# A change to a kernel

A Trainium2 kernel in raw Bass. Each change is traced through the code before it is run; then its result is given, and at the end why.

## The inputs

From the reference program:

~~~python
kernel_name = 'mk_gnn_preln_d1_gnn_r32_1899c2'
_drawn_inputs = setup_inputs
def setup_inputs(seed: int=0):
    np.random.seed(seed)
    _w = jnp.asarray
    def _rec_inputs():
        import jax
        import jax.numpy as jnp
        _gk = jax.random.key(seed)
        x = -0.0006008 + 1.001 * jax.random.normal(jax.random.fold_in(_gk, 1), (3125, 256), jnp.float32)
        _s = jax.random.randint(jax.random.fold_in(_gk, 2), (25000,), 0, 3125, jnp.int32)
        _d = jax.random.randint(jax.random.fold_in(_gk, 3), (25000,), 0, 3125, jnp.int32)
        _loop = jnp.arange(3125, dtype=jnp.int32)
        src = jnp.concatenate([_s, _d, _loop])
        dst = jnp.concatenate([_d, _s, _loop])
        _o = jnp.argsort(dst, stable=True)
        src = src[_o]
        dst = dst[_o]
        edge_attr_16 = 0.000130101 + 1.00012 * jax.random.normal(jax.random.fold_in(_gk, 11), (53125, 16), jnp.float32)
        return (x, src, dst, edge_attr_16)
    x, src, dst, edge_attr_16 = _rec_inputs()
    def _L0_gnn_setup():
        import jax, jax.numpy as jnp
        import numpy as np
        N, NODE_DIM, EDGE_DIM, HIDDEN, E = (10000, 256, 16, 512, 10000)
        key = jax.random.key(seed)
        ks = jax.random.split(key, 12)
        def lin(kw, kb, fan_in, fan_out):
            bound = 1.0 / np.sqrt(fan_in)
            W = jax.random.uniform(kw, (fan_in, fan_out), jnp.float32, -bound, bound)
            b = jax.random.uniform(kb, (fan_out,), jnp.float32, -bound, bound)
            return (W, b)
        node_features = jax.random.normal(ks[0], (N, NODE_DIM), jnp.float32)
        edge_index = jax.random.randint(ks[1], (2, E), 0, N, jnp.int32)
        edge_features = jax.random.normal(ks[2], (E, EDGE_DIM), jnp.float32)
        mW1, mb1 = lin(ks[3], ks[4], 2 * NODE_DIM + EDGE_DIM, HIDDEN)
        mW2, mb2 = lin(ks[5], ks[6], HIDDEN, NODE_DIM)
        uW1, ub1 = lin(ks[7], ks[8], 2 * NODE_DIM, HIDDEN)
        uW2, ub2 = lin(ks[9], ks[10], HIDDEN, NODE_DIM)
        return {'node_features': node_features, 'edge_index': edge_index, 'edge_features': edge_features, 'mW1': mW1, 'mb1': mb1, 'mW2': mW2, 'mb2': mb2, 'uW1': uW1, 'ub1': ub1, 'uW2': uW2, 'ub2': ub2}
    _L0_gnn_all = _L0_gnn_setup()
    _L0_gnn_in = {k: v for k, v in _L0_gnn_all.items() if k in ('mW1', 'mb1', 'mW2', 'mb2', 'uW1', 'ub1', 'uW2', 'ub2')}
    del _L0_gnn_all
    return {'x': x, 'src': src, 'dst': dst, 'edge_attr_16': edge_attr_16, 'L0_gnn_mW1': _L0_gnn_in['mW1'], 'L0_gnn_mb1': _L0_gnn_in['mb1'], 'L0_gnn_mW2': _L0_gnn_in['mW2'], 'L0_gnn_mb2': _L0_gnn_in['mb2'], 'L0_gnn_uW1': _L0_gnn_in['uW1'], 'L0_gnn_ub1': _L0_gnn_in['ub1'], 'L0_gnn_uW2': _L0_gnn_in['uW2'], 'L0_gnn_ub2': _L0_gnn_in['ub2']}
def setup_inputs(seed=0):
    import zlib
    import numpy as np
    out = dict(_drawn_inputs(seed))
    spreads = {}
    factors = {'edge_attr_16': 3.414, 'L0_gnn_mb1': 4.067, 'L0_gnn_ub1': 8.0, 'L0_gnn_ub2': 3.476}
    for name, (base, spread) in spreads.items():
        noise = np.random.default_rng([zlib.crc32(name.encode()), seed]).standard_normal(out[name].shape)
        drawn = base * np.exp(spread * noise) if base else spread * noise
        out[name] = jnp.asarray(drawn.astype(out[name].dtype))
    for name, factor in factors.items():
        out[name] = (out[name] * factor).astype(out[name].dtype)
    return out
~~~

## The kernel

This version passes the check below. Parts that the changes do not touch are left out, as marked.

~~~python
import concourse.bass as bass
import numpy as np
from concourse import mybir
from contextlib import ExitStack
def gnn_layer_kernel(nc, x, src, dst, edge_attr, mW1, mb1, mW2, mb2, uW1, ub1, uW2, ub2, out):
    f32, f32r, bf16, i32 = mybir.dt.float32, mybir.dt.float32r, mybir.dt.bfloat16, mybir.dt.int32
    ALU = mybir.AluOpType
    ACT = mybir.ActivationFunctionType
    AX = mybir.AxisListType
    ds = bass.ds
    N, D = x.shape
    E, DE = edge_attr.shape
    H = mW1.shape[1]
    NP = 125
    NT = N // NP
    EC = E // NP
    KD = D // 128
    KH = H // 128
    PAIR = 256
    NPAIR = (E + NT * (PAIR - 1)) // PAIR
    NPAIR += -NPAIR % 4
    NTILE = 2 * NPAIR
    BC = EC // NT
    NSLOT = 8
    REC = 2 + NSLOT * DE // 2
    RING = 4
    AHEAD = 3
    FIRST = 3
    EPS = 1e-5
    ROUND = 12582912.0
    assert NP * NT == N and NP * EC == E and BC * NT == EC and NT % 2 == 1 and NPAIR % RING == 0
    records = nc.dram_tensor("records", (128 * NTILE, REC), f32).ap()
    B_dram = nc.dram_tensor("B_dram", (N, H), f32).ap()
    cnt_dram = nc.dram_tensor("cnt_dram", (NT, NP), f32).ap()
    U_dram = nc.dram_tensor("U_dram", (NT, 128, KH * NP), f32).ap()
    xh_dram = nc.dram_tensor("xh_dram", (NT, NP, D), f32).ap()
    ctx = ExitStack()
    with ctx:
        def sb(name, shape, dt=f32):
            return ctx.enter_context(nc.sbuf_tensor(name, shape, dt))
        def sem(name):
            return ctx.enter_context(nc.semaphore(name))
        def carver(flat):
            used = [0]
            def carve(rows, words):
                used[0] += words
                assert used[0] <= flat.shape[1]
                return flat[0:rows, used[0] - words:used[0]]
            return carve
# ... lines 50 to 56 left out
        iota1 = sb("iota1", [128, 128])
# ... lines 58 to 63 left out
        S = sb("S", [128, NT, H])
        S_flat = S[:, :, :].rearrange("p t w -> p (t w)")
        carve = carver(S_flat)
# ... lines 67 to 70 left out
        place_f = carve(NP, EC)
        local1 = carve(NP, EC)
        bucket = carve(NP, EC)
        small = carve(NP, 6 * NT).rearrange("p (k a) -> p k a", a=NT)
        small_i = carve(NP, NT).bitcast(i32)
        pair_iota = carve(1, NPAIR)
        bias1 = carve(1, 2 * H)
        bias_out = carve(1, D)
        ub2_rows = carve(NP, D)
        mb2_cols = carve(128, KD)
        before = carve(NP, NP)
        cnt_sb = carve(NP, NT)
        cntT_sb = carve(NT, NP)
        hot_n = carve(NP, 64).bitcast(bf16)
        hot_b = carve(NP, BC * NT // 2 + 1).bitcast(bf16)[:, 0:BC * NT].rearrange("p (c a) -> p c a", a=NT)
        we = [carve(DE, H)] + [carve(DE, H // 2).bitcast(bf16) for _ in range(3)]
        mid = sb("mid", [128, RING * 2 * H])
        g = mid[:, :].rearrange("p (r u h) -> p r u h", r=RING, u=2)
        carve = carver(mid[:, :])
        zero = carve(128, 8 * REC)
        recb_f = carve(NP, 2 * BC * REC)
        recb = recb_f.rearrange("p (r c w) -> p r c w", r=2, c=BC)
        recb_i = recb_f.bitcast(i32).rearrange("p (r c w) -> p r c w", r=2, c=BC)
        recb_bf = recb_f.bitcast(bf16).rearrange("p (r c w) -> p r c w", r=2, c=BC)
        row_i = carve(NP, 2 * BC).bitcast(i32).rearrange("p (r c) -> p r c", r=2)
        ea = carve(NP, 2 * BC * DE).rearrange("p (r c d) -> p r c d", r=2, c=BC)
        carve = carver(mid[:, :])
        S_t = carve(NP, H)
        ST = carve(128, KH * 128).rearrange("p (c n) -> p c n", n=128)
# ... lines 100 to 111 left out
        def sharing(name, *sets):
            for tensors in sets:
                with ExitStack() as one:
                    yield [one.enter_context(nc.sbuf_tensor(*t)) for t in tensors]
            sb(name, [128, max(sum(int(np.prod(shape[1:])) for _, shape, _ in tensors) for tensors in sets)])
        spare = NT * (H - EC)
        (run_t, hot_t), (A_hi, A_lo), (late1, late2) = sharing(
            "kept1", (("run_t", [NP, NT * H], f32), ("hot_t", [NP, NT * H], f32)),
            (("A_hi", [NP, NT, H], f32r), ("A_lo", [NP, NT, H], f32r)),
            (("late1", [128, NT * H], f32), ("late2", [128, NT * H], f32)))
        run_f, hot_f = run_t[:, spare:], hot_t[:, spare:]
        run = run_f.rearrange("p (a c) -> p a c", c=EC)
        hot = hot_f.rearrange("p (a c) -> p a c", c=EC)
        xh_all = late1[0:NP, 0:NT * D].rearrange("p (t d) -> p t d", d=D)
        cnt_rows = late2[:, 0:N]
        (tiles, m2T), (sel, selT, hid_hi, hid_lo) = sharing(
            "kept2", (("tiles", [128, 4 * H], f32), ("m2T", [128, KD, H], f32)),
            (("sel", [128, RING, 2, 128], f32r), ("selT", [128, 2, 2, 128], f32r),
             ("hid_hi", [128, 2, H], f32r), ("hid_lo", [128, 2, H], f32r)))
        B_sb = tiles[0:NP, 0:H]
        U_sb = tiles[:, H:H + KH * NP]
        w_agg = tiles[:, 0:KD * H].rearrange("p (k h) -> p k h", k=KD)
        w_msg2 = tiles[:, KD * H:4 * H].rearrange("p (k d) -> p k d", d=D)
        ps = ctx.enter_context(nc.psum_tensor("ps", [128, 8, 512], f32))
        z_ps = ps[:, 0:2, :]
        S_ps = [ps[0:NP, 2 + b, :] for b in range(2)]
        tr_ps = [ps[:, 6 + b, :].bitcast(bf16).rearrange("p (k n) -> p k n", n=128) for b in range(2)]
        ids_loaded, x_loaded, w_loaded, we_loaded = sem("ids_loaded"), sem("x_loaded"), sem("w_loaded"), sem("we_loaded")
        we_split, we_placed, w3_loaded = sem("we_split"), sem("we_placed"), sem("w3_loaded")
        ea_loaded = [sem(f"ea_loaded{r}") for r in range(2)]
        zero_set, zeroed, iota_set, const_set = sem("zero_set"), sem("zeroed"), sem("iota_set"), sem("const_set")
        chain = sem("chain")
        counts_set, counts_summed, order_done = sem("counts_set"), sem("counts_summed"), sem("order_done")
        hot_b_set, hot_n_set, hot_used, cnt_stored = sem("hot_b_set"), sem("hot_n_set"), sem("hot_used"), sem("cnt_stored")
        e1_set, r1_set, e2_set, rec_built = sem("e1_set"), sem("r1_set"), sem("e2_set"), sem("rec_built")
        scattered = [sem(f"scattered{r}") for r in range(2)]
        norm_step, std_set, h_set, xh_set = sem("norm_step"), sem("std_set"), sem("h_set"), sem("xh_set")
        hT_done, B_done, A_done, U_done = sem("hT_done"), sem("B_done"), sem("A_done"), sem("U_done")
        hT_set, B_set, A_hi_set, A_lo_set, U_set = (sem("hT_set"), sem("B_set"), sem("A_hi_set"), sem("A_lo_set"),
                                                    sem("U_set"))
        B_stored, U_stored, xh_stored, S_zeroed = sem("B_stored"), sem("U_stored"), sem("xh_stored"), sem("S_zeroed")
        rec_loaded = [sem(f"rec_loaded{r}") for r in range(RING)]
        gathered = [[sem(f"gathered{r}_{u}") for u in range(2)] for r in range(RING)]
        sel_set, selb_set, transposed, lhs_set = sem("sel_set"), sem("selb_set"), sem("transposed"), sem("lhs_set")
        lo_set = sem("lo_set")
        z_done, z_summed, hid_set, pair_done, S_added = (sem("z_done"), sem("z_summed"), sem("hid_set"),
                                                         sem("pair_done"), sem("S_added"))
        xh_loaded = sem("xh_loaded")
# ... lines 160 to 168 left out
        def wait(eng, s, n):
            if isinstance(n, int):
                if n > 0:
                    eng.wait_ge(s, n)
            else:
                eng.wait_ge(s, n)
                if eng in nop_engines:
                    eng.nop(nofuse=True)
        def over_blocks(eng, step):
            for t in range(3):
                step(t, t % 2, t // 2)
            with eng.Fori(1, NT // 2 - 1) as i:
                step(2 * i + 1, 1, i)
                step(2 * i + 2, 0, i + 1)
            for t in range(NT - 2, NT):
                step(t, t % 2, t // 2)
        def over_pairs(eng, step):
            for j in range(RING):
                step(j, j, 0)
            with eng.Fori(1, NPAIR // RING - 1) as i:
                for s in range(RING):
                    step(RING * i + s, s, i)
            for j in range(NPAIR - RING, NPAIR):
                step(j, j % RING, j // RING)
        def is_last(j, n):
            return isinstance(j, int) and j >= n
        @block.sync
        def _(sp):
            nop_engines.append(sp)
            sp.dma_start(src_i, src.rearrange("(p c) -> p c", c=EC)).then_inc(ids_loaded, 16)
            sp.dma_start(dst_i, dst.rearrange("(p c) -> p c", c=EC)).then_inc(ids_loaded, 16)
            sp.wait_ge(zero_set, 1)
            sp.dma_start(records.rearrange("(p b c) w -> p b (c w)", p=128, c=8),
# ... lines 202 to 204 left out
            def load_edges(t, r, n):
                wait(sp, rec_built, t - 1)
                sp.dma_start(ea[:, r, :, :].rearrange("p c d -> p (c d)"),
                             ea_v[:, ds(t, 1), :].rearrange("p b w -> p (b w)")).then_inc(ea_loaded[r], 16)
                if isinstance(t, int) and t == 1:
                    sp.dma_start(x_all, x.rearrange("(t p) d -> p t d", p=NP)).then_inc(x_loaded, 16)
                    for w, m in ((w_src, mW1[0:D, :]), (w_dst, mW1[D:2 * D, :]), (w_node[:, :, :], uW1[0:D, :])):
                        sp.dma_start(w, m.rearrange("(k p) h -> p k h", p=128)).then_inc(w_loaded, 16)
                    for row, b in ((bias1[:, 0:H], mb1), (bias1[:, H:2 * H], ub1), (bias_out, ub2)):
                        sp.dma_start(row, b.rearrange("(o h) -> o h", o=1)).then_inc(w_loaded, 16)
                    for k in range(KD):
                        sp.dma_start(mb2_cols[:, k:k + 1], mb2[k * 128:(k + 1) * 128].rearrange("(p o) -> p o", o=1)
                                     ).then_inc(w_loaded, 16)
                    sp.dma_start(we[0], mW1[2 * D:2 * D + DE, :]).then_inc(we_loaded, 16)
                if isinstance(t, int) and t == 2:
                    sp.wait_ge(we_split, 1)
                    for k in range(NSLOT):
                        sp.dma_start(w_edge[k * DE:(k + 1) * DE, :], we[1 + k % 3]).then_inc(we_placed, 16)
            over_blocks(sp, load_edges)
            sp.wait_ge(U_done, NT)
            sp.wait_ge(B_stored, 16 * NT)
            sp.wait_ge(U_stored, 16 * NT)
            for w, m in ((w_agg, uW1[D:2 * D, :]), (w_msg2, mW2), (w_out, uW2)):
                sp.dma_start(w, m.rearrange("(k p) h -> p k h", p=128)).then_inc(w3_loaded, 16)
            sp.wait_ge(cntT_set, 1)
            sp.dma_start(cnt_dram[:, :], cntT_sb).then_inc(cnt_stored, 16)
            for r in range(2):
                sp.wait_ge(scattered[r], 16 * BC * (NT // 2 + 1 - r))
            rec_v = records.rearrange("(p c) w -> p (c w)", c=NTILE)
            def load_records(j, s, n):
                wait(sp, transposed, j - RING + 1)
                wait(sp, z_summed, 2 * (j - RING + 1))
                sp.dma_start(rec[:, s * 2 * REC:(s + 1) * 2 * REC],
                             rec_v[:, ds(2 * REC * j, 2 * REC)]).then_inc(rec_loaded[s], 16)
            over_pairs(sp, load_records)
            sp.wait_ge(z_done, 2 * NPAIR)
            sp.wait_ge(xh_stored, 16)
            sp.dma_start(xh_all, xh_dram.rearrange("t p d -> p t d")).then_inc(xh_loaded, 16)
            sp.wait_ge(cnt_stored, 16)
            sp.dma_start(cnt_rows, cnt_dram.rearrange("(o t) p -> o (t p)", o=1).to_broadcast([128, N])
                         ).then_inc(xh_loaded, 16)
            sp.wait_ge(hid_set, 2 * NPAIR)
            sp.wait_ge(lo_set, NPAIR)
            def load_U(t, r, n):
                wait(sp, o_done, t - 1)
                sp.dma_start(U_t[:, r, :], U_dram[ds(t, 1), :, :].rearrange("t p n -> p (t n)")).then_inc(U_loaded[r], 16)
            over_blocks(sp, load_U)
        @block.gpsimd
        def _(pool):
            nop_engines.append(pool)
            nc.gpsimd.memset(zero, 0.0).then_inc(zero_set, 1)
            for out_ap, pattern, base, mult in ((iota1[:, :], [[1, 128]], 1, 0), (part1[:, :], [[0, 1]], 1, 1),
                                                (pair_iota, [[1, NPAIR]], 0, 0)):
                nc.gpsimd.iota(out_ap, pattern=pattern, base=base, channel_multiplier=mult,
                               allow_small_or_imprecise_dtypes=True).then_inc(iota_set, 1)
            pool.wait_ge(zeroed, 16)
            def scatter(t, r, n):
                wait(pool, rec_built, t + 1)
                for k in range(BC):
                    nc.gpsimd.indirect_dma_start(
                        records[:, :], bass.IndirectOffsetOnAxis(ap=row_i[:, r, k:k + 1], axis=0),
                        recb[:, r, k, :], None).then_inc(scattered[r], 16)
            over_blocks(pool, scatter)
            for r in range(2):
                pool.wait_ge(scattered[r], 16 * BC * (NT // 2 + 1 - r))
            pool.wait_ge(B_stored, 16 * NT)
            def gather(j, s, n):
                wait(pool, rec_loaded[s], 16 * n + 16)
                for u in range(2):
                    wait(pool, hid_set, 2 * (j - RING) + u + 1)
                    if u == 1:
                        wait(pool, lo_set, j - RING + 1)
                    nc.gpsimd.indirect_dma_start(
                        g[:, s, u, :], None, B_dram[:, :],
                        bass.IndirectOffsetOnAxis(ap=rec_i[:, s, u, 0:1], axis=0)).then_inc(gathered[s][u], 16)
            over_pairs(pool, gather)
        @block.scalar
        def _(act):
            a = nc.scalar
            act.wait_ge(const_set, 1)
            act.wait_ge(zeroed, 16)
            def step(t, r, n):
                slots = recb_bf[:, r, :, 4:].rearrange("p c (k d) -> p c k d", d=DE)
                e = ea[:, r, :, :].rearrange("p c (o d) -> p c o d", o=1).to_broadcast([NP, BC, 3, DE])
                wait(act, ea_loaded[r], 16 * n + 16)
                wait(act, scattered[r], 16 * BC * n)
                a.copy(slots[:, :, 0:3, :], e).then_inc(e1_set, 1)
                wait(act, r1_set, t + 1)
                a.copy(slots[:, :, 3:6, :], e).then_inc(e2_set, 1)
                wait(act, norm_step, 3 * t + 2)
                a.activation(stat[:, 8:9], stat[:, 7:8], ACT.Sqrt, bias=epsc[0:NP, :]).then_inc(std_set, 1)
                wait(act, hT_done, t + 1)
                wait(act, U_done, t)
                a.copy(hT[:, :, 0:NP], ps[:, 0, 0:KD * 128].rearrange("p (k n) -> p k n", n=128)[:, :, 0:NP]
                       ).then_inc(hT_set, 1)
                wait(act, B_done, t + 1)
                wait(act, B_stored, 16 * t)
                a.copy(B_sb, ps[0:NP, 1, :]).then_inc(B_set, 1)
                wait(act, B_set, t + 1)
                act.dma_start(B_dram.rearrange("(t p) h -> p t h", p=NP)[:, ds(t, 1), :],
                              B_sb.rearrange("p (t h) -> p t h", t=1)).then_inc(B_stored, 16)
                wait(act, A_done, t + 1)
                a.copy(A_hi[:, ds(t, 1), :], ps[0:NP, 2:3, :]).then_inc(A_hi_set, 1)
                wait(act, U_done, t + 1)
                wait(act, U_stored, 16 * t)
                a.copy(U_sb, ps[:, 3, 0:KH * NP]).then_inc(U_set, 1)
                wait(act, U_set, t + 1)
                act.dma_start(U_dram[ds(t, 1), :, :].rearrange("t p n -> p (t n)"), U_sb).then_inc(U_stored, 16)
            over_blocks(act, step)
            act.wait_ge(xh_set, 2 * NT)
            act.dma_start(xh_dram.rearrange("t p d -> p t d"), x_all).then_inc(xh_stored, 16)
            act.wait_ge(m2T_done, 1)
            for k in range(KD):
                last = a.copy(m2T[:, k, :], ps[:, 4 + k, :])
            last.then_inc(m2T_set, 1)
            for c in range(KH):
                act.wait_ge(upd_done, c + 1)
                last = a.copy(w_upd[:, c, :], ps[:, c, :])
            a.copy(q_upd[:, :], ps[:, 6, 0:KH]).then_inc(upd_set, 1)
            def to_bf16(j, b):
                wait(act, sel_set, j + 1)
                wait(act, transposed, j - 1)
                a.copy(selb[:, b, :, :], sel[:, to_bf16.slot, :, :].bitcast(f32)).then_inc(selb_set, 1)
                to_bf16.slot = (to_bf16.slot + 1) % RING
            def evacuate(j, b):
                wait(act, transposed, j + 1)
                wait(act, z_done, 2 * (j - 1))
                a.copy(selT[:, b, :, :], tr_ps[b][:, 0:2, :])
                a.copy(eT[:, b, :, :], tr_ps[b][:, 2:4, :]).then_inc(lhs_set, 1)
            def pair(j, s, n):
                wait(act, z_summed, 2 * j + 1)
                wait(act, pair_done, j - 1)
                a.activation(hid[:, s % 2, :], g[:, s, 0, :], ACT.Relu).then_inc(hid_set, 1)
                if not is_last(j, NPAIR - 1):
                    evacuate(j + 1, (s + 1) % 2)
                wait(act, z_summed, 2 * j + 2)
                a.activation(hid_hi[:, s % 2, :], g[:, s, 1, :], ACT.Relu).then_inc(hid_set, 1)
                if not is_last(j, NPAIR - 2):
                    to_bf16(j + 2, s % 2)
            to_bf16.slot = 0
            to_bf16(0, 0)
            to_bf16(1, 1)
            evacuate(0, 0)
            over_pairs(act, pair)
            def evacuate_sums(t):
                wait(act, ST_done, t + 1)
                wait(act, u_done, t)
                a.copy(ST[:, :, 0:NP], ps[:, 0, :].rearrange("p (c n) -> p c n", n=128)[:, :, 0:NP]).then_inc(ST_set, 1)
            def store(t):
                wait(act, o_set, t + 1)
                act.dma_start(out.rearrange("(t p) d -> p t d", p=NP)[:, ds(t, 1), :],
                              o_sb.rearrange("p (t d) -> p t d", t=1)).then_inc(o_stored, 16)
            def finish(t, r, n):
                if not is_last(t, NT - 1):
                    evacuate_sums(t + 1)
                wait(act, u_summed, t + 1)
                a.activation(U_t[:, r, :], U_t[:, r, :], ACT.Relu).then_inc(u_set, 1)
                if not (isinstance(t, int) and t == 0):
                    store(t - 1)
# ... lines 364 to 368 left out
        def _(dve):
            v = nc.vector
            steps = [0]
            def link(ins):
                steps[0] += 1
                ins.then_inc(chain, 1)
                dve.wait_ge(chain, steps[0])
# ... lines 376 to 394 left out
            link(v.tensor_scalar_add(local1, local1, 1.0))
            v.scalar_tensor_tensor(local1, bucket, -float(NP), local1, ALU.mult, ALU.add).then_inc(const_set, 1)
            dve.wait_ge(counts_summed, 1)
            tot_ps, bef_ps = ps[0:NP, 0, 0:NT], ps[0:NP, 1, 0:NT]
# ... lines 399 to 405 left out
            link(v.tensor_tensor(base[:, 1:NT], base[:, 1:NT], cum[:, 0:NT - 1], ALU.subtract))
            def places(c0, c1):
                c, w = slice(c0, c1), c1 - c0
                link(v.tensor_tensor(run[:, :, c], run[:, :, c],
                                     base.rearrange("p (a o) -> p a o", o=1).to_broadcast([NP, NT, w]), ALU.add))
                link(v.tensor_tensor(run[:, :, c], run[:, :, c], hot[:, :, c], ALU.mult))
                link(v.tensor_reduce(place_f[:, c], run[:, :, c].rearrange("p a c -> p c a"), AX.X, ALU.add))
                link(v.tensor_copy(src_i[:, c], place_f[:, c]))
                link(v.tensor_scalar(place[:, c], src_i[:, c], 127, None, ALU.bitwise_and))
                link(v.tensor_scalar(src_i[:, c], src_i[:, c], 7, None, ALU.logical_shift_right))
                link(v.scalar_tensor_tensor(place[:, c], place[:, c], float(NTILE), src_i[:, c], ALU.mult, ALU.add))
            places(0, FIRST * BC)
            dve.wait_ge(zeroed, 16)
            def between():
                places(FIRST * BC, EC)
                pb_tmp = run_f[0:1, 0:(NT - 1) * NPAIR].rearrange("p (a j) -> p a j", j=NPAIR)
                link(v.tensor_tensor(
                    pb_tmp, ends[0:1, 0:NT - 1].rearrange("p (a o) -> p a o", o=1).to_broadcast([1, NT - 1, NPAIR]),
                    pair_iota.rearrange("p (o j) -> p o j", o=1).to_broadcast([1, NT - 1, NPAIR]), ALU.is_le))
                link(v.tensor_reduce(place_f[0:1, 0:NPAIR], pb_tmp.rearrange("p a j -> p j a"), AX.X, ALU.add))
                v.tensor_copy(pair_bucket[:, :], place_f[0:1, 0:NPAIR]).then_inc(order_done, 1)
                dve.wait_ge(order_done, 1)
                dve.wait_ge(we_loaded, 16)
                link(v.tensor_copy(we[1], we[0]))
                link(v.tensor_tensor(we[0], we[0], we[1], ALU.subtract))
                link(v.tensor_copy(we[2], we[0]))
                v.tensor_tensor(we[3], we[0], we[2], ALU.subtract).then_inc(we_split, 1)
            def step(t, r, n):
                if isinstance(t, int) and t == FIRST - 1:
                    between()
                slots = recb_bf[:, r, :, 4:].rearrange("p c (k d) -> p c k d", d=DE)
                e = ea[:, r, :, :]
                wait(dve, scattered[r], 16 * BC * n)
                cols = ds(BC * t, BC)
                v.tensor_copy(recb_i[:, r, :, 0], dst_i[:, cols])
                v.tensor_copy(recb[:, r, :, 1], local1[:, cols])
                v.tensor_copy(row_i[:, r, :], place[:, cols])
                wait(dve, e1_set, t + 1)
                v.tensor_tensor(e, e, slots[:, :, 0, :], ALU.subtract).then_inc(r1_set, 1)
                wait(dve, e2_set, t + 1)
                v.tensor_tensor(
                    slots[:, :, 6:8, :], e.rearrange("p c (o d) -> p c o d", o=1).to_broadcast([NP, BC, 2, DE]),
                    slots[:, :, 3:4, :].to_broadcast([NP, BC, 2, DE]), ALU.subtract).then_inc(rec_built, 1)
                if isinstance(t, int) and t == 0:
                    dve.wait_ge(x_loaded, 16)
                    dve.wait_ge(ub2_done, 1)
                    link(v.tensor_copy(ub2_rows, ps[0:NP, 7, 0:D]))
                xt = x_all[:, ds(t, 1), :].rearrange("p t d -> p (t d)")
                v.bn_stats(stat[:, 0:6], xt).then_inc(norm_step, 1)
                wait(dve, norm_step, 3 * t + 1)
                dve.nop(nofuse=True)
                v.bn_aggr(stat[:, 6:8], stat[:, 0:6]).then_inc(norm_step, 1)
                wait(dve, std_set, t + 1)
                v.reciprocal(stat[:, 9:10], stat[:, 8:9]).then_inc(norm_step, 1)
                wait(dve, norm_step, 3 * t + 3)
                wait(dve, hT_done, t)
                v.tensor_scalar(h_t, xt, stat[:, 6:7], stat[:, 9:10], ALU.subtract, ALU.mult).then_inc(h_set, 1)
                wait(dve, h_set, 2 * t + 1)
                v.tensor_scalar_max(h_t, h_t, 0.0).then_inc(h_set, 1)
                wait(dve, h_set, 2 * t + 2)
                v.tensor_tensor(xt, xt, h_t, ALU.add).then_inc(xh_set, 1)
                wait(dve, xh_set, 2 * t + 1)
                v.tensor_tensor(xt, xt, ub2_rows, ALU.add).then_inc(xh_set, 1)
                wait(dve, hot_used, BC * t)
                v.tensor_tensor(hot_b, bucket[:, cols].rearrange("p (c o) -> p c o", o=1).to_broadcast([NP, BC, NT]),
                                cols0.rearrange("p (o a) -> p o a", o=1).to_broadcast([NP, BC, NT]),
                                ALU.is_equal).then_inc(hot_b_set, 1)
                for k in range(BC):
                    wait(dve, hot_used, BC * t + k)
                    v.tensor_scalar(hot_n[:, :], iota1[0:NP, :], recb[:, r, k, 1:2], None, ALU.is_equal
                                    ).then_inc(hot_n_set, 1)
                wait(dve, A_hi_set, t + 1)
                v.tensor_tensor(A_lo[:, ds(t, 1), :], ps[0:NP, 2:3, :], A_hi[:, ds(t, 1), :].bitcast(f32),
                                ALU.subtract).then_inc(A_lo_set, 1)
            over_blocks(dve, step)
            dve.wait_ge(hot_used, BC * NT)
            v.tensor_copy(cnt_sb, ps[0:NP, 5, 0:NT]).then_inc(cnt_set, 1)
            dve.wait_ge(cntT_done, 1)
            v.tensor_copy(cntT_sb, ps[0:NT, 4, 0:NP]).then_inc(cntT_set, 1)
            dve.wait_ge(xh_stored, 16)
            dve.wait_ge(cnt_stored, 16)
            dve.wait_ge(U_done, NT)
            dve.wait_ge(upd_set, 1)
            dve.wait_ge(we_placed, 16 * NSLOT)
            for r in range(2):
                dve.wait_ge(scattered[r], 16 * BC * (NT // 2 + 1 - r))
            def one_hots(j, s, n):
                wait(dve, rec_loaded[s], 16 * n + 16)
                wait(dve, pair_done, j - RING + 1)
                v.tensor_tensor(sel[:, s, :, :], iota1[:, :].rearrange("p (o n) -> p o n", o=1).to_broadcast([128, 2, 128]),
                                rec_f[:, s, :, 1:2].to_broadcast([128, 2, 128]), ALU.is_equal).then_inc(sel_set, 1)
            def add_sums(j, s):
                k = v.value_load(pair_bucket[0:1, ds(j, 1)], min_val=0, max_val=NT - 1)
                row = S[0:NP, ds(k, 1), :].rearrange("p t w -> p (t w)")
                wait(dve, pair_done, j + 1)
                wait(dve, S_added, j)
                v.tensor_tensor(row, row, S_ps[s % 2], ALU.add).then_inc(S_added, 1)
            def pair(j, s, n):
                for u in range(2):
                    wait(dve, gathered[s][u], 16 * n + 16)
                    wait(dve, z_done, 2 * j + u + 1)
                    v.tensor_tensor(g[:, s, u, :], z_ps[:, u, :], g[:, s, u, :], ALU.add).then_inc(z_summed, 1)
                if not (isinstance(j, int) and j == 0):
                    add_sums(j - 1, (s - 1) % RING)
                if not is_last(j, NPAIR - AHEAD):
                    one_hots(j + AHEAD, (s + AHEAD) % RING, n + (s + AHEAD) // RING)
                wait(dve, hid_set, 2 * j + 2)
                v.scalar_tensor_tensor(hid_lo[:, s % 2, :], g[:, s, 1, :], 0.0, hid_hi[:, s % 2, :].bitcast(f32),
                                       ALU.max, ALU.subtract).then_inc(lo_set, 1)
# ... lines 515 to 519 left out
            add_sums(NPAIR - 1, RING - 1)
            dve.wait_ge(S_added, NPAIR)
            dve.wait_ge(hid_set, 2 * NPAIR)
            dve.wait_ge(lo_set, NPAIR)
            def stage(t):
                wait(dve, ST_done, t)
                v.tensor_copy(S_t, S[0:NP, ds(t, 1), :].rearrange("p t w -> p (t w)")).then_inc(S_t_set, 1)
            def output(t):
                wait(dve, o_done, t + 1)
                wait(dve, o_stored, 16 * t)
                v.tensor_tensor(o_sb, ps[0:NP, 4, 0:D], xh_all[:, ds(t, 1), :].rearrange("p t d -> p (t d)"),
                                ALU.add).then_inc(o_set, 1)
            def finish(t, r, n):
# ... lines 533 to 535 left out
                for c in range(KH):
                    U = U_t[:, r, c * NP:(c + 1) * NP]
                    last = v.scalar_tensor_tensor(U, cnt_rows[:, ds(NP * t, NP)], q_upd[:, c:c + 1], U,
                                                  ALU.mult, ALU.add)
                last.then_inc(node_step, 1)
                wait(dve, node_step, t + 1)
                wait(dve, u_done, t + 1)
# ... lines 543 to 550 left out
        def _(pe):
# ... lines 552 to 554 left out
            mm(ps[0:NP, 0, 0:NT], ones[0:NP, 0:NP], cnt, start=True, stop=True)
            mm(ps[0:NP, 1, 0:NT], before, cnt, start=True, stop=True).then_inc(counts_summed, 1)
            pe.wait_ge(const_set, 1)
            pe.wait_ge(w_loaded, 16 * (6 + KD))
            mm(ps[0:NP, 7, 0:D], ones[0:1, 0:NP], bias_out, start=True, stop=True).then_inc(ub2_done, 1)
            def step(t, r, n):
                wait(pe, h_set, 2 * t + 2)
                wait(pe, hT_set, t)
                for k in range(KD):
                    last = nc.tensor.transpose(ps[:, 0, k * 128:k * 128 + NP], h_t[:, k * 128:(k + 1) * 128],
                                               ident[0:NP, 0:NP])
                last.then_inc(hT_done, 1)
                wait(pe, hT_set, t + 1)
                wait(pe, B_set, t)
                for k in range(KD):
                    last = mm(ps[0:NP, 1, :], hT[:, k, 0:NP], w_dst[:, k, :], start=k == 0, stop=k == KD - 1)
                last.then_inc(B_done, 1)
                wait(pe, A_lo_set, t)
                for k in range(KD):
                    mm(ps[0:NP, 2, :], hT[:, k, 0:NP], w_src[:, k, :], start=k == 0, stop=False)
                mm(ps[0:NP, 2, :], ones[0:1, 0:NP], bias1[:, 0:H], start=False, stop=True).then_inc(A_done, 1)
                wait(pe, U_set, t)
                for c in range(KH):
                    o = ps[:, 3, c * NP:(c + 1) * NP]
                    for k in range(KD):
                        mm(o, w_node[:, k, c * 128:(c + 1) * 128], hT[:, k, 0:NP], start=k == 0, stop=False)
                    last = mm(o, bias1[:, H + c * 128:H + (c + 1) * 128], ones[0:1, 0:NP], start=False, stop=True)
                last.then_inc(U_done, 1)
                wait(pe, hot_b_set, t + 1)
                for k in range(BC):
                    wait(pe, hot_n_set, BC * t + k + 1)
                    first = isinstance(t, int) and t == 0 and k == 0
                    last = is_last(t, NT - 1) and k == BC - 1
                    mm(ps[0:NP, 5, 0:NT], hot_n[:, 0:NP], hot_b[:, k, :], start=first, stop=last,
                       skip_group_check=True).then_inc(hot_used, 1)
            over_blocks(pe, step)
            pe.wait_ge(we_placed, 16 * NSLOT)
            pe.wait_ge(order_done, 1)
            pe.wait_ge(cnt_set, 1)
            nc.tensor.transpose(ps[0:NT, 4, 0:NP], cnt_sb, ident[0:NP, 0:NP]).then_inc(cntT_done, 1)
            pe.wait_ge(w3_loaded, 48)
            pe.wait_ge(B_set, NT)
            pe.wait_ge(A_lo_set, NT)
            pe.wait_ge(U_set, NT)
            pe.wait_ge(cntT_set, 1)
            for k in range(KD):
                for c in range(KH):
                    last = nc.tensor.transpose(ps[:, 4 + k, c * 128:(c + 1) * 128],
                                               w_msg2[:, c, k * 128:(k + 1) * 128], ident[:, :])
            last.then_inc(m2T_done, 1)
            for c in range(KH):
                for k in range(KD):
# ... lines 607 to 609 left out
            for c in range(KH):
                for k in range(KD):
                    last = mm(ps[:, c, :], m2T[:, k, c * 128:(c + 1) * 128], w_agg[:, k, :],
                              start=k == 0, stop=k == KD - 1)
                last.then_inc(upd_done, 1)
            pe.wait_ge(upd_set, 1)
            def transposes(j, s):
                wait(pe, selb_set, j + 1)
                wait(pe, lhs_set, j - 1)
                for u in range(2):
                    nc.tensor.transpose(tr_ps[s % 2][:, u, :], selb[:, s % 2, u, :], identb[:, :])
                    last = nc.tensor.transpose(tr_ps[s % 2][:, 2 + u, :], rec_bf[:, s, u, 4:], identb[:, :])
                last.then_inc(transposed, 1)
            def pre_relu(j, s, u, k):
                wait(pe, lhs_set, j + 1)
                wait(pe, z_summed, 2 * (j - 1) + u + 1)
                b = s % 2
                for n, part in enumerate((A_hi, A_lo)):
                    mm(z_ps[:, u, :], selT[0:NP, b, u, :], part[:, ds(k, 1), :].rearrange("p t h -> p (t h)"),
                       start=n == 0, stop=False)
                mm(z_ps[:, u, :], eT[:, b, u, :], w_edge[:, :], start=False, stop=True).then_inc(z_done, 1)
            def sums(j, s, u):
                wait(pe, hid_set, 2 * j + u + 1)
                b = s % 2
                if u == 0:
                    wait(pe, S_added, j - 1)
                    mm(S_ps[b], sel[:, s, 0, 0:NP].bitcast(f32), hid[:, b, :], start=True, stop=False)
                else:
                    wait(pe, lo_set, j + 1)
                    mm(S_ps[b], sel[:, s, 1, 0:NP], hid_hi[:, b, :], start=False, stop=False)
                    mm(S_ps[b], sel[:, s, 1, 0:NP], hid_lo[:, b, :], start=False, stop=True).then_inc(pair_done, 1)
            def pair(j, s, n):
                first = isinstance(j, int) and j == 0
                k = nc.tensor.value_load(pair_bucket[0:1, ds(j, 1)], min_val=0, max_val=NT - 1)
                pre_relu(j, s, 0, k)
                if not is_last(j, NPAIR - 1):
                    transposes(j + 1, (s + 1) % RING)
                if not first:
                    sums(j - 1, (s - 1) % RING, 0)
                pre_relu(j, s, 1, k)
                if not first:
                    sums(j - 1, (s - 1) % RING, 1)
# ... lines 652 to 655 left out
            def transpose_sums(t):
                wait(pe, S_t_set, t + 1)
                wait(pe, ST_set, t)
                for c in range(KH):
                    last = nc.tensor.transpose(ps[:, 0, c * 128:c * 128 + NP], S_t[:, c * 128:(c + 1) * 128],
                                               ident[0:NP, 0:NP])
                last.then_inc(ST_done, 1)
            def output(t, r):
                wait(pe, u_set, t + 1)
                wait(pe, o_set, t)
                for c in range(KH):
                    last = mm(ps[0:NP, 4, 0:D], U_t[:, r, c * NP:(c + 1) * NP], w_out[:, c, :],
                              start=c == 0, stop=c == KH - 1)
                last.then_inc(o_done, 1)
            def finish(t, r, n):
                wait(pe, ST_set, t + 1)
                wait(pe, u_summed, t)
                for c in range(KH):
                    for k in range(KH):
                        last = mm(ps[:, 3, c * NP:(c + 1) * NP], w_upd[:, k, c * 128:(c + 1) * 128], ST[:, k, 0:NP],
                                  start=k == 0, stop=k == KH - 1)
                last.then_inc(u_done, 1)
                if not is_last(t, NT - 1):
                    transpose_sums(t + 1)
                if not (isinstance(t, int) and t == 0):
                    output(t - 1, 1 - r)
# ... lines 682 to 684 left out
_INS = ['x', 'src', 'dst', 'edge_attr_16', 'L0_gnn_mW1', 'L0_gnn_mb1', 'L0_gnn_mW2', 'L0_gnn_mb2', 'L0_gnn_uW1',
        'L0_gnn_ub1', 'L0_gnn_uW2', 'L0_gnn_ub2']
def kernel(**inputs):
# ... lines 688 to 693 left out
    for name in _INS:
        a = _np.ascontiguousarray(inputs[name])
        arrays[f"in_{name}_dram"] = a
        args.append(nc.dram_tensor(f"in_{name}_dram", a.shape, _mybir.dt.from_np(a.dtype), kind="ExternalInput").ap())
    shape = inputs['x'].shape
    args.append(nc.dram_tensor("out_dram", shape, _mybir.dt.float32, kind="ExternalOutput").ap())
# ... lines 700 to 703 left out
~~~

## The check

Each version is built for the chip and then run in the instruction-level simulator with its race detector on. The run must end, and the outputs must be finite and agree with the reference within bounds. A version can fail by a data race, a semaphore race, a deadlock, NaN or inf, wrong values, a read of memory that it has not written, or a refusal by the build. The simulator fills memory that was never written with NaN and refuses most reads of bytes that still belong to an earlier tile.

## Change 1, to the kernel above

~~~diff
--- before.py
+++ after.py
@@ -25,7 +25,7 @@
     REC = 2 + NSLOT * DE // 2
     RING = 4
     AHEAD = 3
-    FIRST = 3
+    FIRST, HALF = 3, 12
     EPS = 1e-5
     ROUND = 12582912.0
     assert NP * NT == N and NP * EC == E and BC * NT == EC and NT % 2 == 1 and NPAIR % RING == 0
@@ -81,7 +81,6 @@
         before = carve(NP, NP)
         cnt_sb = carve(NP, NT)
         cntT_sb = carve(NT, NP)
-        hot_n = carve(NP, 64).bitcast(bf16)
         hot_b = carve(NP, BC * NT // 2 + 1).bitcast(bf16)[:, 0:BC * NT].rearrange("p (c a) -> p c a", a=NT)
         we = [carve(DE, H)] + [carve(DE, H // 2).bitcast(bf16) for _ in range(3)]
         mid = sb("mid", [128, RING * 2 * H])
@@ -124,14 +123,17 @@
         hot = hot_f.rearrange("p (a c) -> p a c", c=EC)
         xh_all = late1[0:NP, 0:NT * D].rearrange("p (t d) -> p t d", d=D)
         cnt_rows = late2[:, 0:N]
-        (tiles, m2T), (sel, selT, hid_hi, hid_lo) = sharing(
-            "kept2", (("tiles", [128, 4 * H], f32), ("m2T", [128, KD, H], f32)),
+        (tiles,), (sel, selT, hid_hi, hid_lo) = sharing(
+            "kept2", (("tiles", [128, (4 + KD) * H], f32),),
             (("sel", [128, RING, 2, 128], f32r), ("selT", [128, 2, 2, 128], f32r),
              ("hid_hi", [128, 2, H], f32r), ("hid_lo", [128, 2, H], f32r)))
         B_sb = tiles[0:NP, 0:H]
         U_sb = tiles[:, H:H + KH * NP]
+        hot_n = tiles[0:NP, 2 * H:2 * H + (BC * NP + 1) // 2].bitcast(bf16)[:, 0:BC * NP].rearrange(
+            "p (c n) -> p c n", n=NP)
         w_agg = tiles[:, 0:KD * H].rearrange("p (k h) -> p k h", k=KD)
         w_msg2 = tiles[:, KD * H:4 * H].rearrange("p (k d) -> p k d", d=D)
+        m2T = tiles[:, 4 * H:].rearrange("p (k h) -> p k h", k=KD)
         ps = ctx.enter_context(nc.psum_tensor("ps", [128, 8, 512], f32))
         z_ps = ps[:, 0:2, :]
         S_ps = [ps[0:NP, 2 + b, :] for b in range(2)]
@@ -142,7 +144,7 @@
         zero_set, zeroed, iota_set, const_set = sem("zero_set"), sem("zeroed"), sem("iota_set"), sem("const_set")
         chain = sem("chain")
         counts_set, counts_summed, order_done = sem("counts_set"), sem("counts_summed"), sem("order_done")
-        hot_b_set, hot_n_set, hot_used, cnt_stored = sem("hot_b_set"), sem("hot_n_set"), sem("hot_used"), sem("cnt_stored")
+        hot_set, hot_used, cnt_stored = sem("hot_set"), sem("hot_used"), sem("cnt_stored")
         e1_set, r1_set, e2_set, rec_built = sem("e1_set"), sem("r1_set"), sem("e2_set"), sem("rec_built")
         scattered = [sem(f"scattered{r}") for r in range(2)]
         norm_step, std_set, h_set, xh_set = sem("norm_step"), sem("std_set"), sem("h_set"), sem("xh_set")
@@ -224,6 +226,7 @@
             sp.wait_ge(U_done, NT)
             sp.wait_ge(B_stored, 16 * NT)
             sp.wait_ge(U_stored, 16 * NT)
+            sp.wait_ge(hot_used, NT)
             for w, m in ((w_agg, uW1[D:2 * D, :]), (w_msg2, mW2), (w_out, uW2)):
                 sp.dma_start(w, m.rearrange("(k p) h -> p k h", p=128)).then_inc(w3_loaded, 16)
             sp.wait_ge(cntT_set, 1)
@@ -283,7 +286,7 @@
             a = nc.scalar
             act.wait_ge(const_set, 1)
             act.wait_ge(zeroed, 16)
-            def step(t, r, n):
+            def build(t, r, n):
                 slots = recb_bf[:, r, :, 4:].rearrange("p c (k d) -> p c k d", d=DE)
                 e = ea[:, r, :, :].rearrange("p c (o d) -> p c o d", o=1).to_broadcast([NP, BC, 3, DE])
                 wait(act, ea_loaded[r], 16 * n + 16)
@@ -291,6 +294,9 @@
                 a.copy(slots[:, :, 0:3, :], e).then_inc(e1_set, 1)
                 wait(act, r1_set, t + 1)
                 a.copy(slots[:, :, 3:6, :], e).then_inc(e2_set, 1)
+            def step(t, r, n):
+                if not is_last(t, NT - 1):
+                    build(t + 1, 1 - r, n + r)
                 wait(act, norm_step, 3 * t + 2)
                 a.activation(stat[:, 8:9], stat[:, 7:8], ACT.Sqrt, bias=epsc[0:NP, :]).then_inc(std_set, 1)
                 wait(act, hT_done, t + 1)
@@ -310,6 +316,7 @@
                 a.copy(U_sb, ps[:, 3, 0:KH * NP]).then_inc(U_set, 1)
                 wait(act, U_set, t + 1)
                 act.dma_start(U_dram[ds(t, 1), :, :].rearrange("t p n -> p (t n)"), U_sb).then_inc(U_stored, 16)
+            build(0, 0, 0)
             over_blocks(act, step)
             act.wait_ge(xh_set, 2 * NT)
             act.dma_start(xh_dram.rearrange("t p d -> p t d"), x_all).then_inc(xh_stored, 16)
@@ -332,11 +339,11 @@
                 a.copy(selT[:, b, :, :], tr_ps[b][:, 0:2, :])
                 a.copy(eT[:, b, :, :], tr_ps[b][:, 2:4, :]).then_inc(lhs_set, 1)
             def pair(j, s, n):
+                if not is_last(j, NPAIR - 1):
+                    evacuate(j + 1, (s + 1) % 2)
                 wait(act, z_summed, 2 * j + 1)
                 wait(act, pair_done, j - 1)
                 a.activation(hid[:, s % 2, :], g[:, s, 0, :], ACT.Relu).then_inc(hid_set, 1)
-                if not is_last(j, NPAIR - 1):
-                    evacuate(j + 1, (s + 1) % 2)
                 wait(act, z_summed, 2 * j + 2)
                 a.activation(hid_hi[:, s % 2, :], g[:, s, 1, :], ACT.Relu).then_inc(hid_set, 1)
                 if not is_last(j, NPAIR - 2):
@@ -416,23 +423,20 @@
                 link(v.scalar_tensor_tensor(place[:, c], place[:, c], float(NTILE), src_i[:, c], ALU.mult, ALU.add))
             places(0, FIRST * BC)
             dve.wait_ge(zeroed, 16)
-            def between():
-                places(FIRST * BC, EC)
+            def pair_buckets():
                 pb_tmp = run_f[0:1, 0:(NT - 1) * NPAIR].rearrange("p (a j) -> p a j", j=NPAIR)
                 link(v.tensor_tensor(
                     pb_tmp, ends[0:1, 0:NT - 1].rearrange("p (a o) -> p a o", o=1).to_broadcast([1, NT - 1, NPAIR]),
                     pair_iota.rearrange("p (o j) -> p o j", o=1).to_broadcast([1, NT - 1, NPAIR]), ALU.is_le))
                 link(v.tensor_reduce(place_f[0:1, 0:NPAIR], pb_tmp.rearrange("p a j -> p j a"), AX.X, ALU.add))
                 v.tensor_copy(pair_bucket[:, :], place_f[0:1, 0:NPAIR]).then_inc(order_done, 1)
-                dve.wait_ge(order_done, 1)
+            def split_edge_weights():
                 dve.wait_ge(we_loaded, 16)
                 link(v.tensor_copy(we[1], we[0]))
                 link(v.tensor_tensor(we[0], we[0], we[1], ALU.subtract))
                 link(v.tensor_copy(we[2], we[0]))
                 v.tensor_tensor(we[3], we[0], we[2], ALU.subtract).then_inc(we_split, 1)
-            def step(t, r, n):
-                if isinstance(t, int) and t == FIRST - 1:
-                    between()
+            def build(t, r, n):
                 slots = recb_bf[:, r, :, 4:].rearrange("p c (k d) -> p c k d", d=DE)
                 e = ea[:, r, :, :]
                 wait(dve, scattered[r], 16 * BC * n)
@@ -446,6 +450,16 @@
                 v.tensor_tensor(
                     slots[:, :, 6:8, :], e.rearrange("p c (o d) -> p c o d", o=1).to_broadcast([NP, BC, 2, DE]),
                     slots[:, :, 3:4, :].to_broadcast([NP, BC, 2, DE]), ALU.subtract).then_inc(rec_built, 1)
+            def step(t, r, n):
+                if not is_last(t, NT - 1):
+                    build(t + 1, 1 - r, n + r)
+                if isinstance(t, int) and t == 1:
+                    split_edge_weights()
+                if isinstance(t, int) and t < 2:
+                    places((FIRST, HALF)[t] * BC, (HALF, NT)[t] * BC)
+                if isinstance(t, int) and t == 2:
+                    pair_buckets()
+                cols = ds(BC * t, BC)
                 if isinstance(t, int) and t == 0:
                     dve.wait_ge(x_loaded, 16)
                     dve.wait_ge(ub2_done, 1)
@@ -466,19 +480,18 @@
                 v.tensor_tensor(xt, xt, h_t, ALU.add).then_inc(xh_set, 1)
                 wait(dve, xh_set, 2 * t + 1)
                 v.tensor_tensor(xt, xt, ub2_rows, ALU.add).then_inc(xh_set, 1)
-                wait(dve, hot_used, BC * t)
+                wait(dve, hot_used, t)
                 v.tensor_tensor(hot_b, bucket[:, cols].rearrange("p (c o) -> p c o", o=1).to_broadcast([NP, BC, NT]),
-                                cols0.rearrange("p (o a) -> p o a", o=1).to_broadcast([NP, BC, NT]),
-                                ALU.is_equal).then_inc(hot_b_set, 1)
-                for k in range(BC):
-                    wait(dve, hot_used, BC * t + k)
-                    v.tensor_scalar(hot_n[:, :], iota1[0:NP, :], recb[:, r, k, 1:2], None, ALU.is_equal
-                                    ).then_inc(hot_n_set, 1)
+                                cols0.rearrange("p (o a) -> p o a", o=1).to_broadcast([NP, BC, NT]), ALU.is_equal)
+                v.tensor_tensor(hot_n, local1[:, cols].rearrange("p (c o) -> p c o", o=1).to_broadcast([NP, BC, NP]),
+                                iota1[0:NP, 0:NP].rearrange("p (o n) -> p o n", o=1).to_broadcast([NP, BC, NP]),
+                                ALU.is_equal).then_inc(hot_set, 1)
                 wait(dve, A_hi_set, t + 1)
                 v.tensor_tensor(A_lo[:, ds(t, 1), :], ps[0:NP, 2:3, :], A_hi[:, ds(t, 1), :].bitcast(f32),
                                 ALU.subtract).then_inc(A_lo_set, 1)
+            build(0, 0, 0)
             over_blocks(dve, step)
-            dve.wait_ge(hot_used, BC * NT)
+            dve.wait_ge(hot_used, NT)
             v.tensor_copy(cnt_sb, ps[0:NP, 5, 0:NT]).then_inc(cnt_set, 1)
             dve.wait_ge(cntT_done, 1)
             v.tensor_copy(cntT_sb, ps[0:NT, 4, 0:NP]).then_inc(cntT_set, 1)
@@ -580,13 +593,13 @@
                         mm(o, w_node[:, k, c * 128:(c + 1) * 128], hT[:, k, 0:NP], start=k == 0, stop=False)
                     last = mm(o, bias1[:, H + c * 128:H + (c + 1) * 128], ones[0:1, 0:NP], start=False, stop=True)
                 last.then_inc(U_done, 1)
-                wait(pe, hot_b_set, t + 1)
+                wait(pe, hot_set, t + 1)
                 for k in range(BC):
-                    wait(pe, hot_n_set, BC * t + k + 1)
                     first = isinstance(t, int) and t == 0 and k == 0
-                    last = is_last(t, NT - 1) and k == BC - 1
-                    mm(ps[0:NP, 5, 0:NT], hot_n[:, 0:NP], hot_b[:, k, :], start=first, stop=last,
-                       skip_group_check=True).then_inc(hot_used, 1)
+                    end = is_last(t, NT - 1) and k == BC - 1
+                    last = mm(ps[0:NP, 5, 0:NT], hot_n[:, k, :], hot_b[:, k, :], start=first, stop=end,
+                              skip_group_check=True)
+                last.then_inc(hot_used, 1)
             over_blocks(pe, step)
             pe.wait_ge(we_placed, 16 * NSLOT)
             pe.wait_ge(order_done, 1)
~~~

### Trace

1. Hunks in order.
 - `HALF = 12` is added.
 - `hot_n` leaves the carve in `S`. It becomes `tiles[0:NP, 2H:2H+1063]`, bf16, `[125, 17, 125]`.
 - `m2T` becomes `tiles[:, 4H:]`, and `tiles` grows to `6*H` words.
 - `hot_b_set` and `hot_n_set` merge into `hot_set`. `hot_used` now counts once per block.
 - SP gains `wait_ge(hot_used, NT)`.
 - ACT and DVE split `build` from `step` and run it one block ahead.
 - ACT `pair` calls `evacuate(j + 1)` first.
 - DVE spreads `places`, `split_edge_weights` and `pair_buckets` over steps 0, 1 and 2, and drops its wait on `order_done`.
 - PE issues 17 count matmuls per block into bank 5 with one increment.

2. Constants: NT=25, EC=425, BC=17, H=512, KD=2, KH=4, NPAIR=232 (59500//256, already a multiple of 4), REC=66. The first set in "kept2" was 2048+1024=3072 words and is now 3072. The second set is 1024+512+1024+1024=3584 and still decides the size. `S` loses 64 carved words, so the carve assertion cannot newly fail. One-element unpacking `(tiles,)` matches the one-entry tuple.

3. Does `hot_n` collide in `tiles`? `B_sb` is words 0..511, `U_sb` 512..1011, `hot_n` 1024..2086. `w_agg` is 0..1023, `w_msg2` 1024..2047, `m2T` 2048..3071. So `hot_n` overlaps `w_msg2` and the first 39 words of `m2T`. The `w_msg2` load follows `sp.wait_ge(hot_used, NT)`, the 25th and last increment. It sits on the last matmul of block 24, and the Trainium skill's TensorE page says matmuls complete in program order. `m2T` is written by ACT after `m2T_done`, which PE issues after `w3_loaded`, later still. This overlap is ordered.

4. Later reuse by `sel`, `selT`, `hid_hi`, `hid_lo`: DVE waits `upd_set`, and ACT has waited `upd_done` through 4, so PE's reads of `m2T` are over. The word positions are those `m2T` had before. Closed.

5. `hot_n` operands: `local1[:, cols]` broadcast to `[125,17,125]` and `iota1` likewise, fp32 SBUF from partition 0, with bf16 output in SBUF. The matmul takes `hot_n[:, k, :]` at byte offset 250k, a multiple of the 2-byte element. All 125x125 values per slice are written. The value equals the former `recb[:, r, k, 1:2]`, because build copied `local1` there. Legal and equal.

6. Hot handshake. Block 0: `wait(dve, hot_used, 0)` is void; DVE writes `hot_b`, then `hot_n` with `hot_set`=1. PE waits 1. Does one increment cover `hot_b` too? Both writes are on the Vector engine, whose queue is strict FIFO with a pipeline flush after each op. Block 1 waits `hot_used` 1, so all 17 matmuls have read. Block 13 waits 13; block 24 waits 24; the final wait is 25. The bank 5 group starts only at t=0, k=0 and ends at t=24, k=16. Counts agree.

7. `build` indices. Step (0,0,0) gives build(1,1,0); (1,1,0) gives build(2,0,1); (2,0,1) gives build(3,1,1). In the loop, (2i+1,1,i) gives (2i+2,0,i+1), and (2i+2,0,i+1) gives (2i+3,1,i+1). The loop ends at t=22 with build(23,1,11). Step 23 (1,11) gives build(24,0,12), and step 24 builds nothing. Every block is built once, with n = t//2.

8. Buffers of build. `ea[r]` is reloaded after `rec_built >= t-1`, so block t-2 is finished. `recb` and `row_i` wait `scattered[r] >= 272*n`: build(2) waits 272, all 17 scatters of block 0. Block 2's scatters need `rec_built` 3, so they cannot fill that count early. On DVE the write of `e` and its later read are separated by `r1_set`, ACT's copy and `e2_set`. Ordered.

9. Could the lookahead deadlock at the start? DVE runs build(0), build(1), places, then waits `x_loaded`; SP issues `x` in load_edges(1) with `rec_built` 0. DVE step 1 runs build(2), whose `ea` load SP issues after `rec_built` 1 and ahead of `sp.wait_ge(we_split, 1)`. The split then runs in step 1, its source having been requested in load_edges(1), and SP goes on. Build(3) in step 2 needs the load after `rec_built` 2, already met. ACT makes the same build calls in the same places. No cycle in the printed lines; part of the SP setup is left out.

10. Place columns. Initially 0..50, blocks 0-2. Step 0 covers 51..203; step 1 covers 204..424. Build(3), in step 2, reads 51..67. The whole range is computed once, before use. `src_i` columns are overwritten only within each call, and build reads `dst_i`.

11. Does `A_hi` overwrite `run` too early? `run_f` starts at word 25*87=2175. `A_hi` blocks 0-3 end at 2047; block 4 ends at 2559. ACT writes block 4 only after DVE's `h_set` 10, which follows `pair_buckets` in step 2. `pb_tmp` (24*232=5568 words from 2175) is read by a linked reduce. `A_lo` over `hot` is DVE's own later write, behind the linked reads of `hot` in `places`. Closed.

12. The dropped `dve.wait_ge(order_done, 1)`: DVE later does `value_load` of `pair_bucket`, a sequencer read needing the copy complete. PE has `pe.wait_ge(order_done, 1)` before the `cntT_done` transpose, and DVE waits `cntT_done`. The completion therefore reaches DVE through PE. The edge-weight ops after the old wait do not touch `pair_bucket`.

13. Moved `evacuate(j + 1)`: it waits `transposed` j+2 and `z_done` 2j. PE pair(j) reaches transposes(j+1) after pre_relu(j,0), which needs `lhs_set` j+1 and `z_summed` 2j-1. The transposes need `selb_set` j+2. ACT gave `lhs_set` j+1 and `selb_set` j+2 in pair(j-1), and DVE gives the sum without ACT pair(j). For j=0, to_bf16(1) gives `selb_set` 2. For j=100, PE's earlier sums(98) need `hid_set` 198 and `lo_set` 99, both preceding. At j=231 there is no evacuate.

14. Is `selT[b]` free then? `z_done` 2j means both matmul groups of pair j-1, the same parity, are complete; `eT` likewise. `tr_ps[b]` is rewritten only after `lhs_set` shows the older copy done, and neighbouring pairs use banks 6 and 7 apart. Hence no bank conflict and no cycle.

15. Weighing: no fault follows from the printed lines. The riskiest new access is `hot_n` lying under `w_msg2` and `m2T`, closed by `sp.wait_ge(hot_used, NT)`. Next is the dropped `order_done` wait, closed by `pe.wait_ge(order_done, 1)` and `dve.wait_ge(cntT_done, 1)`. The forecast is a pass, the remaining doubt lying in omitted setup lines.

Verdict before the run: it passes the check (chance of passing: 90 in 100).

### Result

The version passed the check.

## Why change 1 passed

A near version deadlocked:

~~~text
DeadlockException: Deadlock detected!
simulate(): machine quiescent with 10 timeline(s) still parked — deadlock:
  Core 0: SP waits for DVE, DVE waits for ACT, ACT waits for SP.
  The program has branches, so an instruction said to be still to come may never run.
  Core 0: SP is stuck at I-71 (DMACopy, kernel.py:224): we_split (Sem104) is 0 and must be >= 1. DVE I-1461 (TensorTensor, kernel.py:438) would add 1, but comes 9 instructions after I-1445, where DVE is stuck.
[cut]
~~~

From that version to this one:

~~~diff
--- before.py
+++ after.py
@@ -424,5 +424,5 @@
             places(0, FIRST * BC)
             dve.wait_ge(zeroed, 16)
-            def pairs_and_parts():
+            def pair_buckets():
                 pb_tmp = run_f[0:1, 0:(NT - 1) * NPAIR].rearrange("p (a j) -> p a j", j=NPAIR)
                 link(v.tensor_tensor(
@@ -431,5 +431,5 @@
                 link(v.tensor_reduce(place_f[0:1, 0:NPAIR], pb_tmp.rearrange("p a j -> p j a"), AX.X, ALU.add))
                 v.tensor_copy(pair_bucket[:, :], place_f[0:1, 0:NPAIR]).then_inc(order_done, 1)
-                dve.wait_ge(order_done, 1)
+            def split_edge_weights():
                 dve.wait_ge(we_loaded, 16)
                 link(v.tensor_copy(we[1], we[0]))
@@ -454,8 +454,10 @@
                 if not is_last(t, NT - 1):
                     build(t + 1, 1 - r, n + r)
+                if isinstance(t, int) and t == 1:
+                    split_edge_weights()
                 if isinstance(t, int) and t < 2:
                     places((FIRST, HALF)[t] * BC, (HALF, NT)[t] * BC)
                 if isinstance(t, int) and t == 2:
-                    pairs_and_parts()
+                    pair_buckets()
                 cols = ds(BC * t, BC)
                 if isinstance(t, int) and t == 0:
~~~

The weak place is the new lookahead against SP's program order. In `load_edges` at t = 2, SP issues the `ea` load of block 2, then stops at `sp.wait_ge(we_split, 1)`; the load of block 3 comes only afterwards. DVE step 2 now starts with `build(3)`, whose `wait(dve, e1_set, t + 1)` needs 4. ACT gives that fourth increment only after `ea_loaded[1]` reaches 32, which is the load of block 3. The split must therefore precede `build(3)` on DVE.

`if isinstance(t, int) and t == 1:` with `split_edge_weights()` does this. It follows `build(2)`, whose load SP issues before its stop, and `we[0]` was requested in `load_edges(1)`.

The near version kept the split in `pairs_and_parts()`, called at t == 2 after `build(t + 1, 1 - r, n + r)`. Its message shows the cycle: SP at I-71 with `we_split` 0 needing 1, the increment in DVE I-1461 behind the parked I-1445, DVE waiting for ACT and ACT for SP. The excerpt does not name the semaphores of the last two edges; they are likely `e1_set` and `ea_loaded[1]`. The deciding rule, that a queue blocked at a wait issues nothing behind it, comes from the code's order and the message.

On a chip. No chip run of this version is shown, and a pass in the simulator leaves that open.

The trace in hindsight. The forecast was right. Step 9 decided it: it places the load of block 2 "ahead of `sp.wait_ge(we_split, 1)`" and the split in step 1, before `build(3)`. Step 15 ranks `hot_n` under `w_msg2` as the riskiest access, while the near run broke at step 9's place. Step 6 leans on the flush after each Vector op, which the Trainium skill's VectorE page says is not a data-visibility fence. The pass settles that one increment for `hot_b` and `hot_n` satisfies the checker only. It also settles steps 12 and 13 there: the dropped `order_done` wait raised no race, and the earlier `evacuate` closed no cycle. Step 9 noted that part of the SP setup is left out.

To carry over. When a loop body is changed to build block t + 1 ahead, check each one-off wait in the loading queue: the work that releases it must come, on its own engine, before the first build whose load is issued behind that wait.
